# A change to a kernel

A Trainium2 kernel in Tile for eight cores. Each change is traced through the code before it is run; then its result is given, and at the end why.

## The inputs

From the reference program:

~~~python
kernel_name = 'mk_seq_preln_d1_jaxref_r8_45c972'
~~~

The reference program's inputs, by name, type and shape, before any split over the cores:

~~~text
L0_attn_x: bfloat16 [32, 256, 128]
L0_attn_Wq: bfloat16 [4, 128, 128]
L0_attn_bq: bfloat16 [4, 128]
L0_attn_Wk: bfloat16 [4, 128, 128]
L0_attn_bk: bfloat16 [4, 128]
L0_attn_Wv: bfloat16 [4, 128, 128]
L0_attn_bv: bfloat16 [4, 128]
L0_attn_Wo: bfloat16 [4, 128, 128]
L0_attn_bo: bfloat16 [4, 128]
L0_attn_u_bias: bfloat16 [4, 16, 8]
L0_attn_W1: bfloat16 [4, 512, 128]
L0_attn_b1: bfloat16 [4, 512]
L0_attn_W2: bfloat16 [4, 128, 512]
L0_attn_b2: bfloat16 [4, 128]
L0_attn_ln1_w: bfloat16 [4, 128]
L0_attn_ln1_b: bfloat16 [4, 128]
L0_attn_ln2_w: bfloat16 [4, 128]
L0_attn_ln2_b: bfloat16 [4, 128]
L0_ffn_router_w: bfloat16 [16, 128]
L0_ffn_correction_bias: bfloat16 [16]
L0_ffn_gate_w: bfloat16 [16, 128, 32]
L0_ffn_up_w: bfloat16 [16, 128, 32]
L0_ffn_down_w: bfloat16 [16, 32, 128]
L0_ffn_shared_gate_w: bfloat16 [256, 128]
L0_ffn_shared_up_w: bfloat16 [256, 128]
L0_ffn_shared_down_w: bfloat16 [128, 256]
~~~

## The kernel

This version passes the check below.

~~~python
import numpy as np
import concourse.bass as bass
from concourse import mybir
F32 = mybir.dt.float32
BF16 = mybir.dt.bfloat16
ALU = mybir.AluOpType
ACTF = mybir.ActivationFunctionType
PSUM = bass.MemoryType.PSUM
ENG = mybir.EngineType
NB = 4
NL = 4
S = 256
NH = 16
SC = 8 ** -0.5
def input_shard_spec():
    return {"L0_attn_x": (("core_a", "core_b", "hbm"), None, None)}
def _tables():
    pos = np.arange(S, dtype=np.float64)
    w = 1.0 / 10000.0 ** (np.arange(0, 8, 2, dtype=np.float64) / 8)
    sn = np.sin(pos[None, :] * w[:, None])
    cs = np.cos(pos[None, :] * w[:, None])
    shift = np.where(pos < 1, 0.0, np.where(pos < 4, 10.0, np.where(pos < 8, 25.0, np.where(
        pos < 16, 40.0, np.where(pos < 64, 50.0, 68.0)))))
    tq = np.zeros((128, S), np.float32)
    tk = np.zeros((128, 4, S), np.float32)
    for j in range(4):
        o = 32 * j
        tq[o:o + 8] = SC
        tq[o + 8:o + 12] = sn * SC
        tq[o + 12:o + 16] = cs * SC
        tq[o + 16:o + 20] = sn * SC
        tq[o + 20:o + 24] = cs * SC
        tq[o + 24] = -shift
        tk[o + 8:o + 12, j] = cs
        tk[o + 12:o + 16, j] = cs
        tk[o + 16:o + 20, j] = sn
        tk[o + 20:o + 24, j] = -sn
        tk[o + 24, j] = 1.0
    return tq, tk
class Op:
    __slots__ = ("eng", "dur", "fn", "deps", "prio", "pool", "tile", "users", "start", "end", "idx", "seq", "rel", "due")
LAT = {"PE": 190, "DVE": 120, "ACT": 210, "POOL": 110, "SP": 2300}
WINDOW = 0.0
CHW = 512
PE_MASKS = (10, 11)
V_ENG = "DVE"
PAIRS = ((0, 1), (2, 3))
class Graph:
    def __init__(self, bufs):
        self.ops = []
        self.bufs = bufs
        self.act_seq = []
    def op(self, eng, dur, fn, deps=(), prio=0.0, pool=None, uses=(), seq=None, rel=0.0):
        o = Op()
        o.due = None
        o.eng, o.dur, o.fn, o.prio, o.pool, o.seq = eng, dur, fn, prio, pool, seq
        o.deps = [d for d in list(deps) + list(uses) if d is not None]
        o.users = [o]
        o.rel = rel
        o.tile = None
        o.start = o.end = None
        o.idx = len(self.ops)
        for u in uses:
            u.users.append(o)
        self.ops.append(o)
        return o
    def schedule(self):
        free = {e: 0.0 for e in ("PE", "DVE", "ACT", "POOL", "SP")}
        hist = {p: [] for p in self.bufs}
        todo = {e: [o for o in self.ops if o.eng == e] for e in free}
        order = []
        left = len(self.ops)
        si = 0
        table = None
        pos = {k: i for i, k in enumerate(self.act_seq)}
        for o in self.ops:
            o.due = pos[o.seq[0]] if o.eng == "ACT" and o.seq is not None else 1000
        for o in reversed(self.ops):
            for d in o.deps:
                d.due = min(d.due, o.due)
        chunks = [(k, i) for k in self.act_seq if k[0] == "e" for i in range(6144 // CHW)]
        turn = chunks[:1]
        ci = 0
        while left:
            best = None
            for e, lst in todo.items():
                cands = []
                for o in lst:
                    if e == "ACT":
                        if o.seq is not None and (si >= len(self.act_seq) or o.seq[0] != self.act_seq[si]):
                            continue
                    elif o.seq is not None:
                        kind, n = o.seq
                        ps = pos[n[0]]
                        if ps > si + (1 if kind == "e" else 0) or (kind == "e" and turn[0] != n):
                            continue
                    t = free[e] + (1283 if e == "ACT" and o.seq is not None and o.seq[1] not in ("*", table) else 0)
                    t = max(t, o.rel)
                    ok = True
                    for d in o.deps:
                        if d.end is None:
                            ok = False
                            break
                        t = max(t, d.end + (55 if d.eng == e == "DVE" else 0 if d.eng == e else LAT[d.eng]))
                    if not ok:
                        continue
                    if o.pool is not None:
                        h = hist[o.pool]
                        n = self.bufs[o.pool]
                        if len(h) >= n:
                            for u in h[-n].users:
                                if u.end is None:
                                    ok = False
                                    break
                                t = max(t, u.end + (0 if u.eng == e else LAT[u.eng]))
                        if not ok:
                            continue
                    cands.append((t, o.due, o.prio, o.idx, o))
                if cands:
                    lim = min(c[0] for c in cands) + WINDOW
                    c = min((c for c in cands if c[0] <= lim), key=lambda c: c[1:4])
                    if best is None or c[0] < best[0]:
                        best = c
            assert best is not None, "schedule is stuck"
            t, o = best[0], best[-1]
            dur = o.dur
            if o.eng == "ACT" and o.seq is not None:
                table = table if o.seq[1] == "*" else o.seq[1]
                if o.seq[2]:
                    si += 1
            elif o.seq is not None and o.eng == "PE" and o.seq[0] == "e":
                ci += 1
                turn = chunks[ci:ci + 1]
            o.start = t
            o.end = t + dur
            free[o.eng] = o.end
            if o.pool is not None:
                hist[o.pool].append(o)
            todo[o.eng].remove(o)
            order.append(o)
            left -= 1
        self.order = order
        return order
    def emit(self):
        for o in self.schedule():
            o.fn(o)
def kernel(tc, ins, outs):
    nc = tc.nc
    out = outs[0]
    npbf = mybir.dt.np(BF16) if hasattr(mybir.dt, "np") else None
    import ml_dtypes
    npbf = ml_dtypes.bfloat16
    A = lambda n: ins["L0_attn_" + n]
    M = lambda n: ins["L0_ffn_" + n]
    tq_np, tk_np = _tables()
    tq_d = nc.inline_tensor(tq_np, name="tblq")
    tk_d = nc.inline_tensor(tk_np.reshape(128, 4 * S).astype(npbf), name="tblk")
    idb_d = nc.inline_tensor(np.eye(128).astype(npbf), name="identb")
    kk = np.arange(128)
    mn_d = nc.inline_tensor(np.where(kk[:, None] > kk[None, :], -1.0e30, 0.0).astype(npbf), name="mneg")
    idf_d = nc.inline_tensor(np.eye(16).astype(np.float32), name="identf")
    sel_np = np.zeros((128, 8, 128), np.float32)
    for i in range(8):
        sel_np[i, i, :] = 1.0
    sel_d = nc.inline_tensor(sel_np.reshape(128, 1024).astype(npbf), name="selrows")
    se_np = np.zeros((16, 512), np.float32)
    for e in range(16):
        se_np[e, 32 * e:32 * e + 32] = 1.0
    se_d = nc.inline_tensor(se_np.astype(npbf), name="selexp")
    import contextlib
    with contextlib.ExitStack() as ctx:
        P = lambda name, bufs, **k: ctx.enter_context(tc.tile_pool(name=name, bufs=bufs, **k))
        cst = P("cst", 1)
        sb = P("sb", 2)
        sbs = P("sbs", 4)
        pps = P("pps", 6144 // CHW)
        ps_s = P("ps_s", 2048 // CHW, space=PSUM)
        ps_c = P("ps_c", 1, space=PSUM)
        ps_m = P("ps_m", 3, space=PSUM)
        def mtile():
            return ps_m.tile([128, 512], F32, name="mt", tag="mt")
        xin = cst.tile([128, NB, 2, 128], BF16, name="xin")
        nc.sync.dma_start(out=xin[:].rearrange("p b k c -> p (b k) c"), in_=A("x")[:, :, :].rearrange("b (k p) c -> p (b k) c", p=128))
        idb = cst.tile([128, 128], BF16, name="idb")
        nc.sync.dma_start(out=idb[:], in_=idb_d[:, :])
        R1 = cst.tile([36, 128], BF16, name="R1")
        for i, n in enumerate(("ln1_w", "ln1_b", "ln2_w", "ln2_b", "bv")):
            nc.scalar.dma_start(out=R1[4 * i:4 * i + 4, :], in_=A(n)[:, :])
        nc.scalar.dma_start(out=R1[20:36, :], in_=A("b1")[:, :].rearrange("l (k p) -> (l k) p", p=128))
        bqr = cst.tile([16, 32], BF16, name="bqr")
        nc.scalar.dma_start(out=bqr[:], in_=A("bq")[:, :].rearrange("l (g r) -> (l g) r", g=4))
        ubr = cst.tile([16, 32], BF16, name="ubr")
        nc.scalar.dma_start(out=ubr[:], in_=A("u_bias")[:, :, :].rearrange("l (g j) d -> (l g) (j d)", g=4))
        idf = cst.tile([16, 16], F32, name="idf")
        nc.scalar.dma_start(out=idf[:], in_=idf_d[:, :])
        wraw = {}
        for n in ("Wk", "Wq", "Wv", "Wo"):
            wraw[n] = cst.tile([128, NL, 128], BF16, name="raw" + n)
            nc.sync.dma_start(out=wraw[n][:], in_=A(n)[:, :, :].rearrange("l o i -> o l i"))
        tq = cst.tile([128, S], F32, name="tq")
        nc.scalar.dma_start(out=tq[:], in_=tq_d[:, :])
        KM = [cst.tile([128, NH, S], BF16, name=f"KM{b}") for b in range(NB)]
        def load_km(b, eng):
            eng.dma_start(out=KM[b][:].rearrange("p (g j) t -> p g (j t)", g=4),
                          in_=tk_d[:, :].unsqueeze(1).broadcast_to([128, 4, 4 * S]))
        load_km(0, nc.sync)
        load_km(1, nc.scalar)
        wraw["W1"] = cst.tile([128, NL, 4, 128], BF16, name="rawW1")
        nc.scalar.dma_start(out=wraw["W1"][:], in_=A("W1")[:, :, :].rearrange("l (k p) i -> p l k i", p=128))
        wraw["W2"] = cst.tile([128, NL, 512], BF16, name="rawW2")
        nc.scalar.dma_start(out=wraw["W2"][:], in_=A("W2")[:, :, :].rearrange("l o i -> o l i"))
        load_km(2, nc.scalar)
        mneg = cst.tile([128, 128], BF16, name="mneg")
        nc.scalar.dma_start(out=mneg[:], in_=mn_d[:, :])
        brow = cst.tile([128, 128], BF16, name="brow")
        nc.vector.memset(brow[:], 0.0)
        nc.scalar.dma_start(out=brow[0:4, :], in_=A("bo")[:, :])
        nc.scalar.dma_start(out=brow[4:8, :], in_=A("b2")[:, :])
        sel = cst.tile([128, 8, 128], BF16, name="sel")
        nc.scalar.dma_start(out=sel[:], in_=sel_d[:, :].rearrange("p (i t) -> p i t", i=8))
        load_km(3, nc.scalar)
        gw = cst.tile([128, 16, 32], BF16, name="gw")
        uw = cst.tile([128, 16, 32], BF16, name="uw")
        dw = cst.tile([128, 6, 128], BF16, name="dw")
        rwr = cst.tile([16, 128], BF16, name="rwr")
        sgr = cst.tile([128, 2, 128], BF16, name="sgr")
        sur = cst.tile([128, 2, 128], BF16, name="sur")
        sdr = cst.tile([128, 256], BF16, name="sdr")
        selx = cst.tile([16, 512], BF16, name="selx")
        cbias = cst.tile([128, 16], BF16, name="cbias")
        def load_moe():
            nc.sync.dma_start(out=gw[:], in_=M("gate_w")[:, :, :].rearrange("e c h -> c e h"))
            nc.sync.dma_start(out=uw[:], in_=M("up_w")[:, :, :].rearrange("e c h -> c e h"))
            nc.sync.dma_start(out=dw[:, 0:4, :], in_=M("down_w")[:, :, :].rearrange("(k e) h c -> (e h) k c", k=4))
            nc.sync.dma_start(out=rwr[:], in_=M("router_w")[:, :])
            nc.sync.dma_start(out=sgr[:], in_=M("shared_gate_w")[:, :].rearrange("(k p) c -> p k c", p=128))
            nc.sync.dma_start(out=sur[:], in_=M("shared_up_w")[:, :].rearrange("(k p) c -> p k c", p=128))
            nc.sync.dma_start(out=sdr[:], in_=M("shared_down_w")[:, :])
            nc.sync.dma_start(out=selx[:], in_=se_d[:, :])
            nc.sync.dma_start(out=cbias[:], in_=M("correction_bias")[:].rearrange("(o e) -> o e", o=1).broadcast_to([128, 16]))
        mhalf = cst.tile([128, 2], F32, name="mhalf")
        nc.gpsimd.memset(mhalf[:], -0.5)
        V = cst.tile([128, 36], F32, name="V")
        VB = cst.tile([128, 4], BF16, name="VB")
        vec = lambda i, l: V[:, 4 * i + l:4 * i + l + 1]
        vb1 = lambda l, k: V[:, 20 + 4 * l + k:21 + 4 * l + k]
        BQ = cst.tile([16, 4, 32], F32, name="BQ")
        nc.vector.memset(BQ[:], 0.0)
        nc.vector.memset(BQ[:, :, 24:25], 1.0)
        VQ = cst.tile([128, 16], F32, name="VQ")
        WQ = [cst.tile([128, 4, 4, 32], BF16, name=f"WQ{l}") for l in range(NL)]
        WK = [cst.tile([128, 4, 4, 32], BF16, name=f"WK{l}") for l in range(NL)]
        WT = [cst.tile([128, 4, 128], BF16, name=f"WT{l}") for l in range(NL)]
        W1T = [cst.tile([128, 4, 128], BF16, name=f"W1T{l}") for l in range(NL)]
        W2T = [cst.tile([128, 4, 128], BF16, name=f"W2T{l}") for l in range(NL)]
        VK = [cst.tile([128, 4], F32, name=f"VK{l}") for l in range(NL)]
        for l in range(NL):
            (nc.gpsimd if l < 2 else nc.vector).memset(WK[l][:], 0.0)
            (nc.gpsimd if l < 2 else nc.vector).memset(WQ[l][:], 0.0)
        G = Graph({"m": 3, "c": 1, "s": 2048 // CHW})
        def talloc(o):
            if o.pool == "m":
                o.tile = ps_m.tile([128, 512], F32, name="mt", tag="mt")
            elif o.pool == "s":
                o.tile = ps_s.tile([128, CHW], F32, name="sp", tag="sp")
            elif o.pool == "c":
                o.tile = ps_c.tile([128, 512], F32, name="cp", tag="cp")
            return o.tile
        READY = {}
        def prep_vec():
            def f1(o):
                nc.tensor.transpose(talloc(o)[:].bitcast(BF16)[:, 0:36], R1[:], idb[0:36, 0:36])
            def f2(o):
                vtb = a.tile[:].bitcast(BF16)
                nc.vector.tensor_copy(V[:], vtb[:, 0:36])
                nc.vector.tensor_copy(VB[:], vtb[:, 4:8])
            a = G.op("PE", 60, f1, prio=-3.0, pool="m", rel=6200.0)
            READY["v"] = G.op("DVE", 180, f2, prio=-3.0, uses=[a])
            def f3(o):
                bq3 = bqr[:].rearrange("p (j d) -> p j d", j=4)
                ub3 = ubr[:].rearrange("p (j d) -> p j d", j=4)
                nc.vector.tensor_copy(BQ[:, :, 0:8], bq3)
                nc.vector.tensor_tensor(out=BQ[:, :, 8:16], in0=bq3, in1=ub3, op=ALU.add)
                nc.vector.tensor_copy(BQ[:, :, 16:20], BQ[:, :, 12:16])
                nc.vector.tensor_copy(BQ[:, :, 20:24], BQ[:, :, 8:12])
            b_ = G.op("DVE", 480, f3, prio=-0.5, rel=7400.0)
            t = G.op("PE", 60, lambda o: nc.tensor.transpose(talloc(o)[:, 0:16], BQ[:].rearrange("p j r -> p (j r)"), idf[:]),
                     deps=[b_], prio=-0.5, pool="m", rel=8200.0)
            READY["vq"] = G.op("DVE", 90, lambda o: nc.vector.tensor_copy(VQ[:], t.tile[:, 0:16]), prio=-0.5, uses=[t])
        def prep_attn(l):
            pr = l * 4 - 2.0
            rel = 4.2e3 if l == 0 else 24e3 + 38e3 * (l - 1)
            def f1(o):
                t = talloc(o)[:].bitcast(BF16)
                for i, n in enumerate(("Wq", "Wk", "Wv", "Wo")):
                    nc.tensor.transpose(t[:, 128 * i:128 * i + 128], wraw[n][:, l, :], idb[:])
            a = G.op("PE", 270, f1, prio=pr, pool="m", rel=rel)
            b_ = G.op("DVE", 600, lambda o: nc.vector.tensor_copy(WT[l][:].rearrange("p a b -> p (a b)"), a.tile[:].bitcast(BF16)[:, 0:512]),
                      prio=pr, uses=[a])
            def f2(o):
                q4 = WT[l][:, 0, :].rearrange("p (g j d) -> p g j d", g=4, j=4)
                for (x0, x1, s0) in ((0, 8, 0), (8, 16, 0), (16, 20, 4), (20, 24, 0)):
                    nc.gpsimd.tensor_copy(WQ[l][:, :, :, x0:x1], q4[:, :, :, s0:s0 + x1 - x0])
            k = G.op("POOL", 230, lambda o: nc.gpsimd.tensor_copy(
                WK[l][:, :, :, 0:8], WT[l][:, 1, :].rearrange("p (g j d) -> p g j d", g=4, j=4)), prio=pr, deps=[b_])
            q = G.op("POOL", 820, f2, prio=pr, deps=[b_])
            def f3(o):
                kb = talloc(o)
                for g in range(4):
                    nc.tensor.matmul(kb[:, g:g + 1], lhsT=WK[l][:, g].rearrange("p j r -> p (j r)"), rhs=VB[:, l:l + 1], start=True, stop=True)
            m = G.op("PE", 110, f3, prio=pr, deps=[k, READY["v"]], pool="m")
            v = G.op("DVE", 70, lambda o: nc.vector.tensor_scalar(out=VK[l][:], in0=m.tile[:, 0:4], scalar1=-1.0, scalar2=None, op0=ALU.mult),
                     prio=pr, uses=[m])
            READY["wt", l], READY["wq", l], READY["wk", l], READY["vk", l] = b_, q, k, v
        def prep_ffn(l):
            pr = l * 4 - 1.0
            rel = 18e3 + 38e3 * l
            def f1(o):
                t = talloc(o)[:].bitcast(BF16)
                for k in range(4):
                    nc.tensor.transpose(t[:, 128 * k:128 * k + 128], wraw["W1"][:, l, k, :], idb[:])
                    nc.tensor.transpose(t[:, 512 + 128 * k:640 + 128 * k], wraw["W2"][:, l, 128 * k:128 * k + 128], idb[:])
            a = G.op("PE", 540, f1, prio=pr, pool="m", rel=rel)
            READY["w1", l] = G.op("DVE", 340, lambda o: nc.vector.tensor_copy(
                W1T[l][:].rearrange("p a b -> p (a b)"), a.tile[:].bitcast(BF16)[:, 0:512]), prio=pr, uses=[a])
            READY["w2", l] = G.op("DVE", 340, lambda o: nc.vector.tensor_copy(
                W2T[l][:].rearrange("p a b -> p (a b)"), a.tile[:].bitcast(BF16)[:, 512:1024]), prio=pr, uses=[a])
        sgT = cst.tile([128, 2, 128], BF16, name="sgT")
        suT = cst.tile([128, 2, 128], BF16, name="suT")
        rwT = cst.tile([128, 16], BF16, name="rwT")
        def prep_moe():
            pr = 13.0
            def f1(o):
                t = talloc(o)[:].bitcast(BF16)
                for k in range(2):
                    nc.tensor.transpose(t[:, 128 * k:128 * k + 128], sgr[:, k, :], idb[:])
                    nc.tensor.transpose(t[:, 256 + 128 * k:384 + 128 * k], sur[:, k, :], idb[:])
                    nc.tensor.transpose(t[:, 512 + 128 * k:640 + 128 * k], sdr[:, 128 * k:128 * k + 128], idb[:])
                nc.tensor.transpose(t[:, 768:784], rwr[:], idb[0:16, 0:16])
            def f2(o):
                t = a.tile[:].bitcast(BF16)
                nc.vector.tensor_copy(sgT[:].rearrange("p a b -> p (a b)"), t[:, 0:256])
                nc.vector.tensor_copy(suT[:].rearrange("p a b -> p (a b)"), t[:, 256:512])
                nc.vector.tensor_copy(dw[:, 4:6, :].rearrange("p a b -> p (a b)"), t[:, 512:768])
                nc.vector.tensor_copy(rwT[:], t[:, 768:784])
            a = G.op("PE", 500, f1, prio=pr, pool="m", rel=130e3)
            READY["moe"] = G.op("DVE", 800, f2, prio=pr, uses=[a])
        h = [cst.tile([128, 2, 128], F32, name=f"h{b}") for b in range(NB)]
        VA = [cst.tile([128, 2, NH, 9], BF16, name=f"VA{b}") for b in range(NB)]
        for b in range(NB):
            nc.gpsimd.memset(VA[b][:, :, :, 8:9], 1.0)
        RL = cst.tile([128, NB * NL, 2 * NH], F32, name="RL")
        z_ = [cst.tile([128, 2, 128], BF16, name=f"z{b}") for b in range(NB)]
        xT_ = [cst.tile([128, S], BF16, name=f"xT{b}") for b in range(NB)]
        fT_ = [cst.tile([128, S], BF16, name=f"fT{b}") for b in range(NB)]
        kc_ = [cst.tile([128, 4, S], BF16, name=f"kc{b}") for b in range(NB)]
        qa_ = [cst.tile([128, 4, S], BF16, name=f"qa{b}") for b in range(NB)]
        hid_ = [cst.tile([128, 4, S], BF16, name=f"hid{b}") for b in range(NB)]
        cx_ = [cst.tile([128, 2, NH, 8], BF16, name=f"cx{b}") for b in range(NB)]
        cT_ = [cst.tile([128, S], BF16, name=f"cT{b}") for b in range(NB)]
        HR = {}
        def layernorm(src, eps, z, dep, pr, rel=0.0):
            st = sbs.tile([128, 2, 6], F32, name="st", tag="st", bufs=8)
            mv = sbs.tile([128, 2, 2], F32, name="mv", tag="mv", bufs=8)
            rs = sbs.tile([128, 2], F32, name="rs", tag="rs", bufs=8)
            def f1(o):
                for k in range(2):
                    nc.vector.bn_stats(st[:, k, :], src[:, k, :])
                for k in range(2):
                    nc.vector.bn_aggr(mv[:, k, :], st[:, k, :])
                nc.vector.tensor_scalar(out=rs[:], in0=mv[:, :, 1], scalar1=eps, scalar2=None, op0=ALU.add)
            def f2(o):
                for k in range(2):
                    nc.vector.tensor_scalar(out=z[:, k, :], in0=src[:, k, :], scalar1=mv[:, k, 0:1],
                                            scalar2=rs[:, k:k + 1], op0=ALU.subtract, op1=ALU.mult)
            a = G.op("DVE", 740, f1, deps=dep, prio=pr, rel=rel)
            p = G.op("POOL", 664, lambda o: nc.gpsimd.tensor_tensor(out=rs[:], in0=rs[:], in1=mhalf[:], op=ALU.pow), deps=[a], prio=pr)
            return G.op("DVE", 512, f2, deps=[p], prio=pr)
        def normT(b, dep, eps, w, bias, dst, pr):
            n = layernorm(h[b], eps, z_[b], dep, pr)
            def f1(o):
                t = talloc(o)[:].bitcast(BF16)
                for k in range(2):
                    nc.tensor.transpose(t[:, 128 * k:128 * k + 128], z_[b][:, k, :], idb[:])
            def f2(o):
                t = a.tile[:].bitcast(BF16)
                if w is None:
                    nc.vector.tensor_copy(dst[:], t[:, 0:256])
                else:
                    nc.vector.tensor_scalar(out=dst[:], in0=t[:, 0:256], scalar1=w, scalar2=bias, op0=ALU.mult, op1=ALU.add)
            a = G.op("PE", 132, f1, deps=[n], prio=pr, pool="m")
            return G.op("DVE", 320, f2, deps=[READY["v"]], uses=[a], prio=pr)
        KD = {}
        QE = {}
        VE = {}
        def pre(b, l):
            pr = 4.0 * l + b + 0.2
            xT, kc, qa = xT_[b], kc_[b], qa_[b]
            x = normT(b, [HR[b]], 1e-6, vec(0, l), vec(1, l), xT, pr)
            def kmm(g2):
                def f1(o):
                    kp = talloc(o)
                    for gg in range(2):
                        nc.tensor.matmul(kp[:, 256 * gg:256 * gg + 256], lhsT=WK[l][:, 2 * g2 + gg].rearrange("p j r -> p (j r)"),
                                         rhs=xT[:], start=True, stop=True)
                a = G.op("PE", 262, f1, deps=[x, READY["wk", l]], prio=pr, pool="m")
                def f2(o):
                    nc.vector.tensor_tensor(out=kc[:, 2 * g2:2 * g2 + 2, :], in0=a.tile[:].rearrange("p (g t) -> p g t", g=2),
                                            in1=VK[l][:, 2 * g2:2 * g2 + 2].unsqueeze(2).broadcast_to([128, 2, S]), op=ALU.add)
                return G.op("DVE", 602, f2, deps=[READY["vk", l]], uses=[a], prio=pr)
            ks = [kmm(0), kmm(1)]
            KP = []
            for g2 in range(2):
                def fc(o, g2=g2):
                    for j in range(2):
                        nc.gpsimd.tensor_copy(KM[b][32 * j:32 * j + 8, 8 * g2 + j:8 * g2 + 8:4, :].bitcast(F32),
                                              kc[32 * j:32 * j + 8, 2 * g2:2 * g2 + 2, :].bitcast(F32))
                KP.append(G.op("POOL", 600, fc, deps=[ks[g2]], prio=pr, rel=(9.5e3 + 3.5e3 * b) if l == 0 else 0.0))
            def fd(o):
                for j in range(2, 4):
                    nc.sync.dma_start(out=KM[b][32 * j:32 * j + 8, j:16:4, :], in_=kc[32 * j:32 * j + 8, :, :])
            kd = G.op("SP", 1100, fd, deps=ks, prio=pr, rel=(9.5e3 + 3.5e3 * b) if l == 0 else 0.0)
            KD[b] = [KP[0], KP[1], kd]
            def qmm(g2):
                def f1(o):
                    qp = talloc(o)
                    for gg in range(2):
                        nc.tensor.matmul(qp[:, 256 * gg:256 * gg + 256], lhsT=WQ[l][:, 2 * g2 + gg].rearrange("p j r -> p (j r)"),
                                         rhs=xT[:], start=True, stop=True)
                a = G.op("PE", 262, f1, deps=[x, READY["wq", l]], prio=pr + 0.02, pool="m")
                def f2(o):
                    for gg in range(2):
                        g = 2 * g2 + gg
                        nc.vector.scalar_tensor_tensor(
                            out=qa[:, g, :], in0=a.tile[:, 256 * gg:256 * gg + 256], scalar=VQ[:, 4 * l + g:4 * l + g + 1],
                            in1=tq[:], op0=ALU.add, op1=ALU.mult)
                return G.op("DVE", 792, f2, deps=[READY["vq"]], uses=[a], prio=pr + 0.02)
            QE[b] = [qmm(0), qmm(1)]
            def fv(o):
                vp = talloc(o)
                for k in range(2):
                    nc.tensor.matmul(vp[:, 128 * k:128 * k + 128], lhsT=xT[:, 128 * k:128 * k + 128],
                                     rhs=WT[l][:, 2, :], start=True, stop=True)
            v = G.op("PE", 132, fv, deps=[x, READY["wt", l]], prio=pr + 0.04, pool="m")
            VE[b] = G.op(V_ENG, 331, lambda o: (nc.vector.tensor_copy if V_ENG == "DVE" else nc.scalar.copy)(
                VA[b][:, :, :, 0:8], v.tile[:, 0:256].rearrange("p (k h d) -> p k h d", k=2, h=NH)), uses=[v], prio=pr + 0.04)
        CP = {}
        def att(b, l):
            pr = 4.0 * l + b + 0.3
            qa = qa_[b]
            cpo = None
            chunks = []
            for kb, g2, j2 in ((0, 0, 0), (0, 1, 0), (1, None, 0), (0, 0, 1), (0, 1, 1), (1, None, 1)):
                if CHW == 1024:
                    chunks.append((kb, g2, j2, [(g, 2 * j2 + j) for g in (range(4) if g2 is None else (2 * g2, 2 * g2 + 1)) for j in range(2)]))
                else:
                    for gh in ((0, 1), (2, 3)) if g2 is None else ((2 * g2,), (2 * g2 + 1,)):
                        chunks.append((kb, gh[0] // 2, j2, [(g, 2 * j2 + j) for g in gh for j in range(2)]))
            for n, (kb, g2, j2, heads) in enumerate(chunks):
                p = pr + 0.01 * n
                last = n == len(chunks) - 1
                pts = [None]
                W = S if kb == 0 else 128
                pem = n in PE_MASKS
                f = CHW / 1024.0
                def fs(o, kb=kb, W=W, heads=heads, pem=pem):
                    sp = talloc(o)
                    for i, (g, j) in enumerate(heads):
                        first_ = i % (512 // W) == 0
                        if pem and first_:
                            nb = 512 // W
                            bank = sp[:, W * i:W * i + 512].rearrange("p (j t) -> p j t", j=nb)
                            nc.tensor.matmul(bank[:, :, 0:128], lhsT=idb[:], rhs=mneg[:].unsqueeze(1).broadcast_to([128, nb, 128]),
                                             start=True, stop=False, skip_group_check=True)
                        nc.tensor.matmul(sp[:, W * i:W * i + W], lhsT=KM[b][:, 4 * g + j, 128 * kb:128 * kb + 128],
                                         rhs=qa[:, g, 128 * kb:256], start=not pem, stop=True, skip_group_check=True)
                kd = [KD[b][0], KD[b][1]] if g2 is None else [KD[b][g2]]
                if j2 == 1:
                    kd = [KD[b][2]]
                s1 = G.op("PE", f * (528 + (528 if kb else 264) * pem), fs, deps=kd + (QE[b] if g2 is None else [QE[b][g2]]), prio=p, pool="s",
                          seq=("e", (("e", b, l), n)))
                def fe(o, s1=s1, pts=pts):
                    pts[0] = pps.tile([128, CHW], BF16, name="pt", tag="pt")
                    nc.scalar.activation(pts[0][:], s1.tile[:], ACTF.Exp)
                e0 = e1 = G.op("ACT", 51 + 0.833 * CHW, fe, uses=[s1], prio=p, seq=(("e", b, l), "e", last))
                def fm(o, pts=pts, n=len(heads)):
                    p3 = pts[0][:].rearrange("p (j t) -> p j t", j=n)[:, :, 0:128]
                    nc.gpsimd.affine_select(out=p3, in_=p3, compare_op=ALU.is_ge, fill=0.0,
                                            base=0, pattern=[[0, n], [1, 128]], channel_multiplier=-1)
                if not pem:
                    e1 = G.op("POOL", 95 + (940 if kb else 470) * f, fm, deps=[e1], prio=p)
                def fp(o, kb=kb, W=W, heads=heads, pts=pts, first=(n == 0)):
                    if first:
                        talloc(o)
                        CP[b] = o.tile
                    c4 = CP[b][:, 0:288].rearrange("p (k h d) -> p k h d", k=2, h=NH)
                    for i, (g, j) in enumerate(heads):
                        hd = 4 * g + j
                        for k in ((1,) if kb else (1, 0)):
                            c0 = W * i + (0 if kb else 128 * k)
                            nc.tensor.matmul(c4[:, k, hd, :], lhsT=pts[0][:, c0:c0 + 128],
                                             rhs=VA[b][:, kb, hd, :], start=first and i == 0 and k == 1, stop=True, skip_group_check=True)
                if cpo is None:
                    cpo = G.op("PE", 216 * f, fp, deps=[e1, VE[b]], prio=p, pool="c")
                    pv = cpo
                else:
                    pv = G.op("PE", 216 * f, fp, deps=[e1, VE[b], pv], uses=[cpo], prio=p)
            return cpo, pv
        def post(b, l, cpo, pv):
            pr = 4.0 * l + b + 0.5
            cx, cT = cx_[b], cT_[b]
            def f1(o):
                c4 = cpo.tile[:, 0:288].rearrange("p (k h d) -> p k h d", k=2, h=NH)
                r = RL[:, l * NB + b, :].rearrange("p (k h) -> p k h", k=2)
                nc.vector.reciprocal(r, c4[:, :, :, 8])
                nc.vector.tensor_tensor(out=cx[:], in0=c4[:, :, :, 0:8], in1=r.unsqueeze(3).broadcast_to([128, 2, NH, 8]), op=ALU.mult)
            a = G.op("DVE", 720, f1, deps=[pv], uses=[cpo], prio=pr)
            def f2(o):
                t = talloc(o)[:].bitcast(BF16)
                for k in range(2):
                    nc.tensor.transpose(t[:, 128 * k:128 * k + 128], cx[:, k].rearrange("p h d -> p (h d)"), idb[:])
            t1 = G.op("PE", 132, f2, deps=[a], prio=pr, pool="m")
            c = G.op("DVE", 260, lambda o: nc.vector.tensor_scalar(
                out=cT[:], in0=t1.tile[:].bitcast(BF16)[:, 0:256], scalar1=vec(4, l), scalar2=None, op0=ALU.add), uses=[t1], prio=pr)
            def f3(o):
                ot = talloc(o)
                for k in range(2):
                    ob = ot[:, 128 * k:128 * k + 128]
                    nc.tensor.matmul(ob, lhsT=sel[:, l, :], rhs=brow[:], start=True, stop=False)
                    nc.tensor.matmul(ob, lhsT=cT[:, 128 * k:128 * k + 128], rhs=WT[l][:, 3, :], start=False, stop=True)
            m = G.op("PE", 264, f3, deps=[c], prio=pr, pool="m")
            HR[b] = G.op("DVE", 335, lambda o: nc.vector.tensor_tensor(
                out=h[b][:].rearrange("p k c -> p (k c)"), in0=m.tile[:, 0:256],
                in1=h[b][:].rearrange("p k c -> p (k c)"), op=ALU.add), uses=[m], prio=pr)
        def ffn(b, l):
            pr = 4.0 * l + b + 0.7
            fT, hid = fT_[b], hid_[b]
            x = normT(b, [HR[b]], 1e-6, vec(2, l), vec(3, l), fT, pr)
            gs = []
            for k2 in range(2):
                def f1(o, k2=k2):
                    f = talloc(o)
                    for kk in range(2):
                        nc.tensor.matmul(f[:, 256 * kk:256 * kk + 256], lhsT=W1T[l][:, 2 * k2 + kk, :], rhs=fT[:], start=True, stop=True)
                a = G.op("PE", 262, f1, deps=[x, READY["w1", l]], prio=pr, pool="m", seq=("g", (("g", b, l), k2)))
                def f2(o, k2=k2, a=a):
                    for kk in range(2):
                        k = 2 * k2 + kk
                        nc.scalar.activation(hid[:, k, :], a.tile[:, 256 * kk:256 * kk + 256], ACTF.Gelu, bias=vb1(l, k))
                gs.append(G.op("ACT", 716, f2, uses=[a], prio=pr, seq=(("g", b, l), "g", k2 == 1)))
            def f3(o):
                ot = talloc(o)
                for t in range(2):
                    ob = ot[:, 128 * t:128 * t + 128]
                    nc.tensor.matmul(ob, lhsT=sel[:, 4 + l, :], rhs=brow[:], start=True, stop=False)
                    if l == NL - 1:
                        nc.tensor.matmul(ob, lhsT=idb[:], rhs=xin[:, b, t, :], start=False, stop=False)
                    for k in range(4):
                        nc.tensor.matmul(ob, lhsT=hid[:, k, 128 * t:128 * t + 128], rhs=W2T[l][:, k, :], start=False, stop=(k == 3))
            m = G.op("PE", 660, f3, deps=gs + [READY["w2", l]], prio=pr, pool="m")
            HR[b] = G.op("DVE", 335, lambda o: nc.vector.tensor_tensor(
                out=h[b][:].rearrange("p k c -> p (k c)"), in0=m.tile[:, 0:256],
                in1=h[b][:].rearrange("p k c -> p (k c)"), op=ALU.add), uses=[m], prio=pr)
        fin = cst.tile([128, NB, 2, 128], BF16, name="fin")
        every = cst.tile([128, 8, NB, 2, 128], BF16, name="every")
        thr = cst.tile([128, 4, 4], F32, name="thr")
        nc.gpsimd.memset(thr[:], 0.0)
        nc.gpsimd.affine_select(out=thr[:], in_=thr[:], compare_op=ALU.is_ge, fill=1.0, base=0,
                                pattern=[[-1, 4], [1, 4]], channel_multiplier=0)
        MX = {}
        def moe_in(b):
            MX[b] = normT(b, [HR[b]], 1e-5, None, None, xT_[b], 16.0 + b)
        def route(pair):
            pr = 16.0 + pair[-1] + 0.1
            nm = pair[0]
            T = lambda n, shp, dt=F32: cst.tile(shp, dt, name=f"{n}{nm}")
            N = 2 * len(pair)
            def f1(o):
                lg = talloc(o)
                for i, b in enumerate(pair):
                    for k in range(2):
                        c = 16 * (2 * i + k)
                        nc.tensor.matmul(lg[:, c:c + 16], lhsT=xT_[b][:, 128 * k:128 * k + 128], rhs=rwT[:], start=True, stop=True)
            lgo = G.op("PE", 120, f1, deps=[MX[b] for b in pair] + [READY["moe"]], prio=pr, pool="m", seq=("t", (("t", nm), 0)))
            sc = T("sc", [128, N, 16])
            th = G.op("ACT", 120, lambda o: nc.scalar.activation(sc[:].rearrange("p k e -> p (k e)"), lgo.tile[:, 0:16 * N], ACTF.Tanh, scale=0.5),
                      uses=[lgo], prio=pr, seq=(("t", nm), "*", True))
            sbi = T("sbi", [128, N, 16])
            hi, lo = T("hi", [128, 4 * N, 2]), T("lo", [128, 4 * N, 2])
            t1, t2, gs = T("t1", [128, 4 * N]), T("t2", [128, 4 * N]), T("gs", [128, N, 4])
            ge, eq = T("ge", [128, N, 4, 4]), T("eq", [128, N, 4, 4])
            rk = T("rk", [128, N, 4])
            mk, mr, m8 = T("mk", [128, N, 16]), T("mr", [128, N, 16]), T("m8", [128, N, 8])
            wsel, ws, cw = T("wsel", [128, N, 16]), T("ws", [128, N]), T("cw", [128, N, 16], BF16)
            V_ = nc.vector
            def r1(o):
                V_.tensor_scalar(out=sc[:], in0=sc[:], scalar1=0.5, scalar2=0.5, op0=ALU.mult, op1=ALU.add)
                V_.tensor_tensor(out=sbi[:], in0=sc[:], in1=cbias[:].unsqueeze(1).broadcast_to([128, N, 16]), op=ALU.add)
                s5 = sbi[:].rearrange("p k (g a c) -> p (k g) a c", g=4, a=2)
                V_.tensor_tensor(out=hi[:], in0=s5[:, :, :, 0], in1=s5[:, :, :, 1], op=ALU.max)
                V_.tensor_tensor(out=lo[:], in0=s5[:, :, :, 0], in1=s5[:, :, :, 1], op=ALU.min)
                V_.tensor_tensor(out=t1[:], in0=hi[:, :, 0], in1=hi[:, :, 1], op=ALU.min)
                V_.tensor_tensor(out=t2[:], in0=lo[:, :, 0], in1=lo[:, :, 1], op=ALU.max)
                V_.tensor_tensor(out=t1[:], in0=t1[:], in1=t2[:], op=ALU.max)
                V_.tensor_tensor(out=t2[:], in0=hi[:, :, 0], in1=hi[:, :, 1], op=ALU.max)
                V_.tensor_tensor(out=gs[:].rearrange("p k g -> p (k g)"), in0=t1[:], in1=t2[:], op=ALU.add)
            def r2(o):
                gj = gs[:].unsqueeze(2).broadcast_to([128, N, 4, 4])
                gi = gs[:].unsqueeze(3).broadcast_to([128, N, 4, 4])
                V_.tensor_tensor(out=ge[:], in0=gj, in1=gi, op=ALU.is_gt)
                V_.tensor_tensor(out=eq[:], in0=gj, in1=gi, op=ALU.is_equal)
                V_.tensor_tensor(out=eq[:], in0=eq[:], in1=thr[:].unsqueeze(1).broadcast_to([128, N, 4, 4]), op=ALU.mult)
                V_.tensor_tensor(out=ge[:], in0=ge[:], in1=eq[:], op=ALU.add)
                V_.tensor_reduce(out=rk[:], in_=ge[:], op=ALU.add, axis=mybir.AxisListType.X)
                V_.tensor_scalar(out=rk[:], in0=rk[:], scalar1=1.5, scalar2=-1.0e30, op0=ALU.is_ge, op1=ALU.mult)
                V_.tensor_tensor(out=mk[:].rearrange("p k (g a) -> p (k g) a", g=4), in0=sbi[:].rearrange("p k (g a) -> p (k g) a", g=4),
                                 in1=rk[:].rearrange("p k g -> p (k g)").unsqueeze(2).broadcast_to([128, 4 * N, 4]), op=ALU.add)
                for k in range(N):
                    V_.max(m8[:, k, :], mk[:, k, :])
                V_.tensor_copy(m8[:, :, 4:8], m8[:, :, 0:1].broadcast_to([128, N, 4]))
                for k in range(N):
                    V_.match_replace(out=mr[:, k, :], in_to_replace=m8[:, k, :], in_values=mk[:, k, :], imm_value=-3.0e38)
            def r3(o):
                V_.tensor_tensor(out=wsel[:], in0=mk[:], in1=mr[:], op=ALU.not_equal)
                V_.tensor_tensor(out=wsel[:], in0=wsel[:], in1=sc[:], op=ALU.mult)
                V_.tensor_reduce(out=ws[:], in_=wsel[:], op=ALU.add, axis=mybir.AxisListType.X)
                V_.tensor_scalar(out=ws[:], in0=ws[:], scalar1=1e-20, scalar2=None, op0=ALU.add)
                V_.reciprocal(ws[:], ws[:])
                V_.tensor_tensor(out=cw[:], in0=wsel[:], in1=ws[:].unsqueeze(2).broadcast_to([128, N, 16]), op=ALU.mult)
            a = G.op("DVE", 1300, r1, deps=[th], prio=pr)
            a = G.op("DVE", 1900, r2, deps=[a], prio=pr)
            a = G.op("DVE", 850, r3, deps=[a], prio=pr)
            cT = cst.tile([16, N, 128], BF16, name=f"cwT{nm}")
            def f3(o):
                t = talloc(o)[:].bitcast(BF16)
                for k in range(N):
                    nc.tensor.transpose(t[0:16, 128 * k:128 * k + 128], cw[:, k, :], idb[:])
            t3 = G.op("PE", 66 * N, f3, deps=[a], prio=pr, pool="m")
            return cT, G.op("DVE", 65 + 133 * N, lambda o: nc.vector.tensor_copy(
                cT[:].rearrange("p k t -> p (k t)"), t3.tile[:].bitcast(BF16)[0:16, 0:128 * N]), uses=[t3], prio=pr)
        def experts(b, i, cT, cdep):
            pr = 16.0 + b + 0.2
            hb = h[b][:].rearrange("p k c -> p (k c)")
            xT = xT_[b]
            hm = cst.tile([128, 6, S], BF16, name=f"hm{b}")
            hs = []
            def wsel_(c, shared, routed):
                if c < 4:
                    return routed[:, 4 * c:4 * c + 4, :].rearrange("p e h -> p (e h)")
                return shared[:, c - 4, :]
            for c2 in (2, 0, 1):
                sg = cst.tile([128, 512], BF16, name=f"sg{b}{c2}")
                hv = hm[:, 2 * c2:2 * c2 + 2, :].rearrange("p a b -> p (a b)")
                def fg(o, c2=c2):
                    t = talloc(o)
                    for i in range(2):
                        nc.tensor.matmul(t[:, 256 * i:256 * i + 256], lhsT=wsel_(2 * c2 + i, sgT, gw), rhs=xT[:], start=True, stop=True)
                def fu(o, c2=c2):
                    t = talloc(o)
                    for i in range(2):
                        nc.tensor.matmul(t[:, 256 * i:256 * i + 256], lhsT=wsel_(2 * c2 + i, suT, uw), rhs=xT[:], start=True, stop=True)
                gp = G.op("PE", 262, fg, deps=[MX[b], READY["moe"]], prio=pr, pool="m", seq=("s", (("s", b), c2)))
                si = G.op("ACT", 480, lambda o, sg=sg, gp=gp: nc.scalar.activation(sg[:], gp.tile[:], ACTF.Silu), uses=[gp], prio=pr,
                          seq=(("s", b), "s", c2 == 1))
                up = G.op("PE", 262, fu, deps=[MX[b], READY["moe"], gp], prio=pr, pool="m")
                hu = G.op("DVE", 600, lambda o, sg=sg, up=up, hv=hv: nc.vector.tensor_tensor(out=hv, in0=up.tile[:], in1=sg[:], op=ALU.mult),
                          deps=[si], uses=[up], prio=pr)
                if c2 < 2:
                    ceb = cst.tile([128, 512], BF16, name=f"ceb{b}{c2}")
                    def fc(o, c2=c2):
                        t = talloc(o)
                        for j in range(2):
                            c = 2 * c2 + j
                            nc.tensor.matmul(t[:, 256 * j:256 * j + 256], lhsT=selx[:, 128 * c:128 * c + 128],
                                             rhs=cT[:, 2 * i:2 * i + 2, :].rearrange("p k t -> p (k t)"), start=True, stop=True)
                    ce = G.op("PE", 262, fc, deps=[cdep], prio=pr, pool="m", seq=("c", (("c", b), c2)))
                    cc = G.op("ACT", 480, lambda o, ce=ce, ceb=ceb: nc.scalar.copy(ceb[:], ce.tile[:]), uses=[ce], prio=pr,
                              seq=(("c", b), "*", c2 == 1))
                    hu = G.op("POOL", 600, lambda o, ceb=ceb, hv=hv: nc.gpsimd.tensor_tensor(out=hv, in0=ceb[:], in1=hv, op=ALU.mult),
                              deps=[hu, cc], prio=pr)
                hs.append(hu)
            def fo(o):
                t = talloc(o)
                for k in range(2):
                    for c in (4, 5, 0, 1, 2, 3):
                        nc.tensor.matmul(t[:, 128 * k:128 * k + 128], lhsT=hm[:, c, 128 * k:128 * k + 128], rhs=dw[:, c, :],
                                         start=(c == 4), stop=(c == 3))
            om = G.op("PE", 790, fo, deps=hs, prio=pr, pool="m")
            G.op("DVE", 335, lambda o: nc.vector.tensor_tensor(
                out=fin[:, b].rearrange("p k c -> p (k c)"), in0=om.tile[:, 0:256], in1=hb, op=ALU.add), uses=[om], prio=pr)
        prep_vec()
        prep_attn(0)
        h0 = [layernorm(xin[:, b], 1e-5, h[b], [], b * 0.25 - 1, rel=3600.0) for b in range(NB)]
        for b in range(NB):
            HR[b] = h0[b]
        prep_ffn(0)
        for b in range(NB):
            pre(b, 0)
        G.op("SP", 4000, lambda o: load_moe(), prio=30.0, rel=60e3)
        for l in range(NL):
            if l + 1 < NL:
                prep_attn(l + 1)
                prep_ffn(l + 1)
            else:
                prep_moe()
            for b in range(NB):
                post(b, l, *att(b, l))
                ffn(b, l)
                if l + 1 < NL:
                    pre(b, l + 1)
        for b in range(NB):
            moe_in(b)
        for pair in PAIRS:
            cT, cd = route(pair)
            for i, b in enumerate(pair):
                experts(b, i, cT, cd)
        seq = []
        for l in range(NL):
            seq += [("e", 0, l), ("e", 1, l)]
            seq += [("g", 0, l), ("e", 2, l), ("e", 3, l), ("g", 1, l), ("g", 2, l), ("g", 3, l)]
        seq += [("t", 0), ("s", 0), ("c", 0), ("s", 1), ("c", 1), ("t", 2), ("s", 2), ("s", 3), ("c", 2), ("c", 3)]
        G.act_seq = seq
        with tc.manual_schedule(engines={ENG.Activation, ENG.PE, ENG.DVE, ENG.Pool, ENG.SP}):
            G.emit()
        with tc.collective(replica_groups=[list(range(8))], shared_outs=[every[:]], sems=1) as cc:
            (recv,) = cc.sems
            cc.remote_dma_broadcast_einops(every[:].rearrange("p r b k c -> p r (b k c)"),
                                           fin[:].rearrange("p b k c -> p (b k c)"), remote_sem=recv, repeat="R p f -> S p R f")
            cc.wait_inc(recv, 16, acquire=[every[:]])
        for r in range(8):
            eng = (nc.sync, nc.scalar)[r % 2]
            eng.dma_start(out=out[4 * r:4 * r + 4].rearrange("b (k p) c -> p b k c", p=128), in_=every[:, r])
~~~

## The check

Each version is built for the chip and then run in the instruction-level simulator with its race detector on. The run must end, and the outputs must be finite and agree with the reference within bounds. A version can fail by a data race, a semaphore race, a deadlock, NaN or inf, wrong values, a read of memory that it has not written, or a refusal by the build. The simulator fills memory that was never written with NaN and refuses most reads of bytes that still belong to an earlier tile. Tile gives a tile its slot at its first write; tiles of one tag take their slots in the order in which the code first writes them, while other ready work may be reordered; a deadlock over slots is found when the kernel is built. The race detector takes semaphore waits and drains, with what follows from them, as order. Queue order serves between TensorE's matmuls and transposes, except in the row-tile case below; on another engine it does not order a compute instruction's write after an earlier compute instruction's read, whatever the distance. It also counts as data races, when nothing orders them, two engines on one PSUM bank and 32-partition quadrant, reads included; two matmuls from different row tiles of one tiling mode into one bank and quadrant; and two Pool instructions in which different Q7 cores both read or both write the same 16 partitions, the cores being counted from each operand's start partition. A wait on an engine's compute instruction covers its earlier compute instructions. Most reads of SBUF or PSUM bytes last written under another tensor's name are refused, padding included.

## Change 1, to the kernel above

~~~diff
--- before.py
+++ after.py
@@ -41,8 +41,8 @@
     __slots__ = ("eng", "dur", "fn", "deps", "prio", "pool", "tile", "users", "start", "end", "idx", "seq", "rel", "due")
 LAT = {"PE": 190, "DVE": 120, "ACT": 210, "POOL": 110, "SP": 2300}
 WINDOW = 0.0
-CHW = 512
-PE_MASKS = (10, 11)
+CHW = 1024
+PE_MASKS = ()
 V_ENG = "DVE"
 PAIRS = ((0, 1), (2, 3))
 class Graph:
@@ -716,8 +716,7 @@
                 experts(b, i, cT, cd)
         seq = []
         for l in range(NL):
-            seq += [("e", 0, l), ("e", 1, l)]
-            seq += [("g", 0, l), ("e", 2, l), ("e", 3, l), ("g", 1, l), ("g", 2, l), ("g", 3, l)]
+            seq += [("e", b, l) for b in range(NB)] + [("g", b, l) for b in range(NB)]
         seq += [("t", 0), ("s", 0), ("c", 0), ("s", 1), ("c", 1), ("t", 2), ("s", 2), ("s", 3), ("c", 2), ("c", 3)]
         G.act_seq = seq
         with tc.manual_schedule(engines={ENG.Activation, ENG.PE, ENG.DVE, ENG.Pool, ENG.SP}):
~~~

### Trace

1. Diff, in order.
 - `CHW = 1024`: tag "sp" goes from 4 × [128,512] F32 to 2 × [128,1024] F32. Tag "pt" goes from 12 × [128,512] to 6 × [128,1024] BF16. It also sets the chunk lists, `f`, the ACT duration and `Graph`'s "s" count.
 - `PE_MASKS = ()`: `pem` is False everywhere, so `mneg` loses its matmuls and every chunk uses Pool's `affine_select`.
 - `seq`: per layer e0 e1 e2 e3 g0 g1 g2 g3. ACT order and the `due` values taken from g0, e2 and e3 change.

2. Space. An "sp" tile is 4096 B, two banks, so two tiles take 4 banks. With "cp" 1 and "mt" 3 the total is 8 of 8, as before. "pt" is 6 × 2048 = 12288 B against 12 × 1024, unchanged.

3. Chunks. The `CHW == 1024` branch gives 6. n=0 (kb 0, g2 0, j2 0) holds (0,0),(0,1),(1,0),(1,1), four heads × W 256 = 1024. n=2 (kb 1, g2 None) holds 4 × 2 heads × W 128 = 1024. n=5 is the same with j2=1. `6144 // CHW` is 6, matching `turn`. All 16 heads are covered for both kb.

4. Score matmuls. Outputs start at multiples of 256 or 128 columns, so none crosses a bank. `start=not pem` is True; each start clears bank bits but not data, and no score region is accumulated onto. That matches the Trainium skill's PSUM page. One Exp reads 1024 fp32 over two banks; the advanced-details page says trn2 can read several PSUM banks in one instruction.

5. Masks. For n=0, `p3` is [128,4,128] out of j=4, t=256: queries 0..127 against keys 0..127. For n=5 it is [128,8,128]. Pattern `[[0, n],[1, 128]]` with multiplier -1 keeps t ≥ p. Does Exp before masking overflow where PE masks are gone? Those are kb 1, j2=1 chunks, whose queries carry shift 68. Chunk n=2 of the j2=0 heads takes the same path, and select replaces values rather than multiplying them. The values themselves are not printed; nothing suggests scores above 150.

6. PV. `start=first and i == 0 and k == 1` occurs once per "cp" tile; the other columns overwrite with clear bits, then kb 1 adds. The `pv` chain keeps chunk 0 first. Columns: `c0 = 256*i + 128*k` for kb 0 and 128*i for kb 1. Correct.

7. Is `mneg` unread a problem? It is written by one DMA and simply released.

8. Could the list scheduler stick? PE takes e chunks in `turn` order, allowed one act_seq position ahead; g matmuls wait for their own position. e(b,l+1) needs g(b,l), which precedes it. "c" needs `post` of the previous b, which depends on earlier e work and that b's `VE[b]`. No cycle is visible.

9. Slots of "pt" are absent from `Graph`. Exp of chunk i+6 needs PV of chunk i; PE would lock if `fs` of i+8 (needing exp i+6 to free its "s" slot) preceded PV i in PE order. What delays PV? `VE[b]` now inherits due g(b), after e3, so K and Q work of b1..b3 outranks it on PE and DVE.

10. Estimate at a layer boundary, 0 = end of gelu 0. Q of b0 ends near 10.8 µs, K near 9.3. e0's first three exps follow; chunk 3 waits for the KM DMA (1100 + 2300), about 12.8 µs. e0's exps end near 16.2, exp(e1,0) near 17.1, so `fs`(e1,2) comes after 17 µs. `fv` of b0 gets an "m" slot near 13 µs, while x2 is still pending; later "m" users then need that slot back, and VE0 ends near 14.8. PV(e0,0) lands near 15, ahead of 17. VE1 is likewise forced by the three-slot ring, near 16.3.

11. Layer 0: the norms of all four b overlap, which could starve `fv` longer. Against that, KP and kd have rel 9.5 µs + 3.5 µs per b, and kd1 cannot deliver before about 16.4. This stretches the exps. The order was not computed exactly; margin is probably positive.

12. Pool load over four e phases: 4 × (4 × 565 + 2 × 1035) = 17.3 µs plus four pows, 2.7 µs, against 21.7 µs of Exp. Masks therefore keep up and PV does not drift six chunks behind.

13. Ordering. Every changed access is on Tile tiles, whose waits are generated from accessors; no manual semaphore moved.

14. Weighing. Shapes, banks, masks and sums hold. The riskiest place is the six-slot "pt" reuse against PE order; the "m" pool line `for u in h[-n].users` pulls VE forward and keeps PV ahead. The forecast is a pass, with a slot deadlock as the residual.

Verdict before the run: it passes the check (chance of passing: 79 in 100).

### Result

The version deadlocked.

~~~text
concourse.bass_interp.DeadlockException: Deadlock detected!
Tile pt_818 (needed by I-819, InstActivation from kernel.py::484) is waiting for a slot of tag 'pt' (without tag= or offset=, a tile's tag is its name) of pool 'pps' (bufs=6); all of that tag's slots are held by pt_694, pt_716, pt_746, pt_763, pt_778, pt_802.
Tile sp_842 (needed by I-843, InstMatmult from kernel.py::475) is waiting for a slot of tag 'sp' (without tag= or offset=, a tile's tag is its name) of pool 'ps_s' (bufs=2); all of that tag's slots are held by sp_807, sp_820.
If the tiles on a line above must be live at the same time, raise bufs= for their tag or give some of them another tag.
Core 0, ins I-834, InstActivation from kernel.py::484 deadlocked waiting for instruction I-819, InstActivation from kernel.py::484 to start in instruction I-834
Core 0, ins I-844, InstMatmult from kernel.py::475 deadlocked waiting for instruction I-843, InstMatmult from kernel.py::475 to start in instruction I-844
Core 0, ins I-845, InstMatmult from kernel.py::475 deadlocked waiting for instruction I-843, InstMatmult from kernel.py::475 to start in instruction I-845
Core 0, ins I-847, InstMatmult from kernel.py::475 deadlocked waiting for instruction I-843, InstMatmult from kernels/tile
~~~

## Trying a fix

Step 9 found this: Exp I-819 wants pt_818 while six "pt" tiles, pt_694 to pt_802, await PV; matmul I-843 (sp_842) heads PE, both "sp" slots, sp_807 and sp_820, being held. `Graph` must count "pt" slots, with PV as their users; the cut message adds nothing needed.

~~~diff
--- before.py
+++ after.py
@@ -258,5 +258,5 @@
             (nc.gpsimd if l < 2 else nc.vector).memset(WK[l][:], 0.0)
             (nc.gpsimd if l < 2 else nc.vector).memset(WQ[l][:], 0.0)
-        G = Graph({"m": 3, "c": 1, "s": 2048 // CHW})
+        G = Graph({"m": 3, "c": 1, "s": 2048 // CHW, "p": 6144 // CHW})
         def talloc(o):
             if o.pool == "m":
@@ -483,5 +483,5 @@
                     pts[0] = pps.tile([128, CHW], BF16, name="pt", tag="pt")
                     nc.scalar.activation(pts[0][:], s1.tile[:], ACTF.Exp)
-                e0 = e1 = G.op("ACT", 51 + 0.833 * CHW, fe, uses=[s1], prio=p, seq=(("e", b, l), "e", last))
+                e0 = e1 = G.op("ACT", 51 + 0.833 * CHW, fe, uses=[s1], prio=p, pool="p", seq=(("e", b, l), "e", last))
                 def fm(o, pts=pts, n=len(heads)):
                     p3 = pts[0][:].rearrange("p (j t) -> p j t", j=n)[:, :, 0:128]
@@ -502,8 +502,8 @@
                                              rhs=VA[b][:, kb, hd, :], start=first and i == 0 and k == 1, stop=True, skip_group_check=True)
                 if cpo is None:
-                    cpo = G.op("PE", 216 * f, fp, deps=[e1, VE[b]], prio=p, pool="c")
+                    cpo = G.op("PE", 216 * f, fp, deps=[e1, VE[b]], uses=[e0], prio=p, pool="c")
                     pv = cpo
                 else:
-                    pv = G.op("PE", 216 * f, fp, deps=[e1, VE[b], pv], uses=[cpo], prio=p)
+                    pv = G.op("PE", 216 * f, fp, deps=[e1, VE[b], pv], uses=[cpo, e0], prio=p)
             return cpo, pv
         def post(b, l, cpo, pv):
~~~

Exp i+6 is now emitted only after PV i, and a score matmul only after the Exp that frees its "sp" slot, so both slot waits point backwards. No space changes. The new order could leave the scheduler with no candidate, but PV i needs only `VE[b]`, its mask and earlier PVs, and the "cp" tile of the next b cannot overtake. Wrong values or a race hidden behind the deadlock remain possible. Chance of passing: 88 in 100.

The patched version passed the check.

The run confirms that modelling "pt" in `Graph` removes the deadlock. It did not test the hunks singly, nor was the patched version run on a chip. It cures the fault: the slots already required PV i before Exp i+6. No overlap or part of the change is lost. "PV i needs only `VE[b]`, its mask and earlier PVs" omits, for a first PV, the "cp" slot. "adds nothing needed" guesses at left-out lines. "st", "mv" and "rs" remain unmodelled.

## Why change 1 failed

Under `tc.manual_schedule` the emitted order is kept, so no use that frees a slot may stand in its engine's queue behind an instruction that waits, directly or through others, for the write that needs the slot. Emitting each such use before that write is enough. `Graph` ensures that order through `for u in h[-n].users`, but only for an op with a `pool`, and the Exp had none. Before the change the emitted order happened to keep PV close enough; no line enforced it. The message names no PV matmul. That the PVs of held tiles stood behind the blocked score matmul follows from the code: ahead of it on PE they would have run and freed their tiles.

On a chip. The build stops while the instructions are being ordered, so no program exists and nothing reaches a chip.

The trace in hindsight. Step 9 found the right place. Step 10 then closed it with a rough estimate ("PV(e0,0) lands near 15, ahead of 17"), and step 11 admitted "The order was not computed exactly" yet concluded "margin is probably positive", which the run refuted.

Step 12's average Pool load bounds no backlog, and its sum leaves out the `KP` copies, two of 600 per batch or 4.8 µs a layer. With them Pool has 24.8 µs of work against 21.7 µs of Exp if all fall in the e phases, so "Masks therefore keep up" did not follow.

Step 14 named the `h[-n].users` line as closing the risk. That loop runs only for an op with a `pool`, and `e0` had none; a three-slot "m" ring puts no bound on PV lag. The new `seq` runs four batches, 24 Exps, without a Gelu between, against six slots. The patched version puts the Exp and its PV under that line, so PV lag is bounded by rule and no longer by an estimate.

Step 2's slot and bank counts hold.

To carry over. When a change reorders or lengthens a run of producers under a hand-written scheduler with a fixed emitted order, check that every tile tag with limited slots is modelled in that scheduler, with its last readers as users. An unmodelled tag with fewer slots than tiles can be called safe if dependencies bound its live tiles, the exact order is computed or the build is run; a rough estimate is not enough.
